# A change to a kernel

A Trainium2 kernel in raw Bass. Each change is traced through the code before it is run; then its result is given, and at the end why.

## The inputs

From the reference program:

~~~python
kernel_name = 'mk_adaln_d1_jaxref_r8_17d791'
~~~

The reference program's inputs, by name, type and shape:

~~~text
L0_attn_hidden: float32 [8, 256, 256]
L0_attn_W_pack: float32 [256, 4096]
L0_attn_W_o: float32 [2048, 256]
L0_attn_conv_k: float32 [8, 2]
L0_attn_conv_v: float32 [8, 2]
L0_ffn_w_norm: float32 [256]
L0_ffn_w_router: float32 [256, 32]
L0_ffn_w_gate: float32 [32, 256, 176]
L0_ffn_w_up: float32 [32, 256, 176]
L0_ffn_w_down: float32 [32, 176, 256]
L0_ffn_sw_gate: float32 [256, 704]
L0_ffn_sw_up: float32 [256, 704]
L0_ffn_sw_down: float32 [704, 256]
L0_ffn_w_shared_gate: float32 [256, 1]
L0_c: float32 [8, 256]
L0_wmod: float32 [256, 1536]
~~~

## The kernel

This version passes the check below. Parts that the changes do not touch are left out, as marked.

~~~python
from contextlib import ExitStack
import concourse.bass as bass
from concourse import mybir
F32 = mybir.dt.float32
F32R = mybir.dt.float32r
I32 = mybir.dt.int32
ALU = mybir.AluOpType
ACT = mybir.ActivationFunctionType
AXX = mybir.AxisListType.X
PN = 128
B, S, H = 8, 256, 256
HC = H // PN
NH, NKV, HD = 16, 8, 128
E, TOPK, F, CAP = 32, 4, 176, 128
FH = F // 2
FS = 704
FT = -(-FS // PN)
NPAIR = B // 2
LAST = NPAIR - 1
TOK = 2 * S
TT = TOK // PN
GROUPS = NKV
UNITS = 4 * GROUPS
# ... lines 24 to 30 left out
RING = 8
HALF = RING // 2
# ... lines 33 to 35 left out
WC = QKV // 8
W_FREE = NU - UNITS // 2
# ... lines 38 to 43 stand in the diff
    ctx = ExitStack()
    with ctx:
        def sb(name, shape, dt=F32, where=ctx):
            return where.enter_context(nc.sbuf_tensor(name, shape, dt))
# ... lines 48 to 55 stand in the diff
        cosT = sb("cosT", [PN, S])
        sinT = sb("sinT", [PN, S])
        mask = sb("mask", [PN, 3 * PN])
        ident = sb("ident", [PN, PN])
# ... lines 60 to 62 left out
        wnorm = sb("wnorm", [PN, H])
        cwk = sb("cwk", [PN, 2 * NKV])
        cwv = sb("cwv", [PN, 2 * NKV])
        modT = sb("modT", [PN, 4, B])
        scT = sb("scT", [PN, HC, B])
# ... lines 68 to 75 stand in the diff
        att = ExitStack()
        hT_hi = sb("hT_hi", [PN, 2, HC, TOK], F32R, att)
        hT_lo = sb("hT_lo", [PN, 2, HC, TOK], F32R, att)
        hst = sb("hst", [PN, HC, TOK], F32, att)
        qsw = sb("qsw", [PN, NQSW, TOK], F32, att)
# ... lines 81 to 106 left out
        mod = sb("mod", [B, 4 * H], F32, mods)
        gabs = sb("gabs", [B, H], F32, mods)
        gsgn = sb("gsgn", [B, H], F32, mods)
        mods.close()
        xnT_hi = sb("xnT_hi", [PN, HC, TOK], F32R, att)
# ... lines 112 to 118 stand in the diff
        rms = sb("rms", [PN, 3, TT], F32, att)
        zz = sb("zz", [PN, TT, E + TOPK], F32, att)
        top8 = sb("top8", [PN, TT, 8], F32, att)
        key8 = sb("key8", [PN, TT, 8], F32, att)
        red = sb("red", [PN, 4, TT], F32, att)
        ex = sb("ex", [PN, TT, E], F32, att)
        chosen = sb("chosen", [PN, TT, E], F32, att)
# ... lines 126 to 136 stand in the diff
            w_hi[j] = sb(f"w_hi{j}", [PN, HC, WC], F32R, proj_w)
            raws = ExitStack()
            wraw[j] = sb(f"wraw{j}", [PN, HC, WC], F32, raws)
            raws.close()
            w_lo[j] = sb(f"w_lo{j}", [PN, HC, WC], F32R, proj_w)
        proj_w.close()
        exps = ExitStack()
        sw_hi = sb("sw_hi", [PN, HC, 2 * FS], F32R, exps)
        sw_stack = ExitStack()
# ... lines 146 to 153 stand in the diff
        xs_lo = sb("xs_lo", [PN, 2, HC, TOK], F32R)
        hs = sb("hs", [PN, FT, TOK])
# ... lines 156 to 171 stand in the diff
        U = [bank("U0"), bank("U1"), bank("U2")]
        OUT = [bank("OUT0"), bank("OUT1")]
        XB = bank("XB")
        SC = (U[0], U[1])
        PT = (U[2], OUT[0])
        YE = (OUT[1], XB)
# ... lines 178 to 184 left out
        ld_c, ld_ident, ld_wm, ld_xin, ld_xres, ld_bcm = sem("ld_c"), sem("ld_ident"), sem("ld_wm"), sem("ld_xin"), sem("ld_xres"), sem("ld_bcm")
        ld_wmr, ld_const, ld_wr, ld_wo = sem("ld_wmr"), sem("ld_const"), sem("ld_wr"), sem("ld_wo")
        ld_w = [sem(f"ld_w{j}") for j in range(8)]
        st_mod, st_zero, st_base, st_xnt, st_scat = sem("st_mod"), sem("st_zero"), sem("st_base"), sem("st_xnt"), sem("st_scat")
        silu_done, sct_ps, sct_done, mod_ps, rows_done, mod_done, modt_ps, modt_done = (
            sem(n) for n in ("silu_done", "sct_ps", "sct_done", "mod_ps", "rows_done", "mod_done", "modt_ps", "modt_done"))
        w_hi_done, w_lo_done, wr_hi_done, wr_lo_done, fills = (
            sem(n) for n in ("w_hi_done", "w_lo_done", "wr_hi_done", "wr_lo_done", "fills"))
        dve_own, act_own, pool_own = sem("dve_own"), sem("act_own"), sem("pool_own")
        var1, std1_done, xhat_done, ht_ps, ht_used, h_hi_done, h_lo_done = (
            sem(n) for n in ("var1", "std1_done", "xhat_done", "ht_ps", "ht_used", "h_hi_done", "h_lo_done"))
        pj_ps, pj_act, pj_dve, t2_done, rope_done, k0_done, kc_done, vt_ps, vn_done = (
            sem(n) for n in ("pj_ps", "pj_act", "pj_dve", "t2_done", "rope_done", "k0_done", "kc_done", "vt_ps", "vn_done"))
        sc_ps, sneg_done, exp_done, rinv_done, norm_done, pt_ps, pt_done, pv_ps, ot_done = (
# ... lines 199 to 216 stand in the diff
        sw_hi_done, sw_lo_done, sh_ps, sg2_done, hs_done, dn_ps, shrow_done = (
            sem(n) for n in ("sw_hi_done", "sw_lo_done", "sh_ps", "sg2_done", "hs_done", "dn_ps", "shrow_done"))
# ... lines 219 to 233 left out
        def rows(ap, row):
            return ap[bass.ds(row, PN), :]
# ... lines 236 to 255 left out
        def _(sp):
            sp.dma_start(c_sb[:, :], c_in).then_inc(ld_c, 16)
            sp.dma_start(ident[:, :], ident_t).then_inc(ld_ident, 16)
# ... lines 259 to 268 left out
                w_load(j)
            sp.dma_start(wo[:, :, :], w_o.rearrange("(n p) h -> p n h", p=PN)).then_inc(ld_wo, 16)
# ... lines 271 to 278 stand in the diff
            next_x(1)
            sp.wait_ge(mod_done, 1)
            sp.dma_start(mod_d, mod[:, :]).then_inc(st_mod, 16)
            sp.wait_ge(st_mod, 16)
            def pair_loads(p):
                if p > 0:
                    sp.wait_ge(base_done, 2 * p)
                for b in range(2):
                    sp.dma_start(bcm[:, b, :], mod_d[2 * p + b:2 * p + b + 1, :].rearrange("a n -> (a n)")
                                 .partition_broadcast(PN)).then_inc(ld_bcm, 16)
                sp.dma_start(xres[:, :, :], x_pair(p)).then_inc(ld_xres, 16)
            def pair_stores(p):
                sp.wait_ge(base_done, 2 * p + 2)
                sp.dma_start(base_d[bass.ds(p * TOK, TOK), :].rearrange("(t p) h -> p t h", p=PN), h2[:, :, :]).then_inc(st_base, 16)
                sp.wait_ge(xnt_hi_done, 2 * p + 2)
                sp.wait_ge(xnt_lo_done, 2 * p + 2)
# ... lines 295 to 304 stand in the diff
                if p == NPAIR - 2:
                    sp.wait_ge(pj_ps, W_FREE)
                    for n, src in enumerate((sw_gate, sw_up)):
                        sp.dma_start(swraw[:, :, n * FS:(n + 1) * FS], src.rearrange("(c p) f -> p c f", p=PN)).then_inc(ld_sw, 16)
                pair_stores(p)
                pair_loads(p + 1)
            def shared_inputs(q):
                for dst, part in ((xs_hi, 0), (xs_lo, 1)):
                    sp.dma_start(dst[:, q % 2, :, :].bitcast(F32), xnt_d[q, :, part, :, :]).then_inc(ld_xs[q % 2], 16)
            sp.wait_ge(pj_ps, NU)
# ... lines 315 to 375 stand in the diff
        def _(act):
            own = Chain(act, act_own)
# ... lines 378 to 381 left out
            for dst, src in ((mask[:, :], mask_t), (tri[:, :], tri_t),
# ... lines 383 to 385 left out
                act.dma_start(dst, src).then_inc(ld_const, 16)
# ... lines 387 to 398 left out
            def prepare_hi(p, c):
                act.wait_ge(ht_used, HC * p + (c + 1))
                if p > 1:
                    act.wait_ge(pj_ps, UNITS * (p - 1))
# ... lines 403 to 532 left out
            def shared_rows(q, t):
                act.wait_ge(dn_ps, TT * q + (t + 1))
                act.activation(shrow[:, TT * q + t, :], DN[t % 2][:, 0:H], ACT.Copy, scale=sgate[:, q, t:t + 1]).then_inc(shrow_done, 1)
            def expert_slot(n):
                if 0 <= n - 1 < E:
                    act.wait_ge(gu_ps, n)
                    if n - 1 >= 2:
                        act.wait_ge(hh_done, n - 2)
                    act.activation(sgl[:, (n - 1) % 2, :], SC[(n - 1) % 2][:, 0:F], ACT.Silu).then_inc(sgl_done, 1)
                if 0 <= n - 2 < E:
                    act.wait_ge(hh_ps, n - 1)
                    if n - 2 >= 2:
                        act.wait_ge(ye_ps, n - 3)
                    act.activation(hhT[:, (n - 2) % 2, :], PT[(n - 2) % 2][0:FH, 0:2 * PN], ACT.Copy).then_inc(hht_done, 1)
# ... lines 547 to 568 left out
            for q in range(2, NPAIR):
                for f in range(FT):
                    silu_of(q, f)
# ... lines 572 to 587 stand in the diff
                n = rope_number(m)
                pool.wait_ge(pj_act, m + 1)
                pool.tensor_tensor(pair3(qsw[:, n % NQSW, :]), pair3(qsw[:, n % NQSW, :]), both(sinT[:, :]),
                                   ALU.mult).then_inc(t2_done, 1)
                pool.wait_ge(t2_done, n + 1)
                pool.wait_ge(pj_dve, m + 1)
# ... lines 594 to 609 stand in the diff
                pool.wait_ge(yg_done, 2 * p + (b + 1))
                pool.tensor_tensor(xres[:, t, :], xres[:, t, :], yg[:, b, :, :], ALU.add).then_inc(x1_done, 1)
            def of_rows(b, part):
                return bcm[:, b, part * H:(part + 1) * H].unsqueeze(1).broadcast_to([PN, 2, H])
            def post_base(p, b):
                h = h2[:, 2 * b:2 * b + 2, :]
                pool.wait_ge(xn_done, 2 * p + (b + 1))
                own(pool.tensor_tensor(h, h, of_rows(b, 3), ALU.mult))
                pool.tensor_tensor(h, h, xres[:, 2 * b:2 * b + 2, :], ALU.add).then_inc(base_done, 1)
# ... lines 619 to 628 stand in the diff
                p, l = post_step(n)
                if p >= 0 and n < NU:
                    if l == 3:
                        post_x1(p, 0)
# ... lines 633 to 668 stand in the diff
                return gball[:, 2 * q:2 * q + 2, :].unsqueeze(2).broadcast_to([PN, 2, 2, H])
            def batches(ap):
                return ap.rearrange("p (b t) h -> p b t h", b=2)
            def with_shared(q):
                rows_q = shrow[:, TT * q:TT * (q + 1), :]
# ... lines 674 to 682 stand in the diff
                if e == 4:
                    pool.wait_ge(ld_gb, 16)
# ... lines 685 to 700 stand in the diff
            combine(1)
            combine(2)
        @block.vector
        def _(dve):
            own = Chain(dve, dve_own)
            dve.wait_ge(sct_ps, 1)
            dve.tensor_copy(scT[:, :, :], U[0][:, 0:HC * B].rearrange("p (c b) -> p c b", b=B)).then_inc(sct_done, 1)
            def mod_features():
# ... lines 709 to 711 left out
                dve.tensor_scalar(modT[:, 2:4, :], by_k[:, 2:4, :], 1.0, None, ALU.add).then_inc(modt_done, 1)
# ... lines 713 to 739 left out
            def project(m):
# ... lines 741 to 743 left out
                if r == 2:
                    if G >= 1:
                        dve.wait_ge(vt_ps, G)
                    dve.scalar_tensor_tensor(pair3(vT[:, :]), pair3(PJ[m % 2][:, :]), cwv[:, 2 * g + 1:2 * g + 2],
                                             v0[:, :, 0:S], ALU.mult, ALU.add).then_inc(pj_dve, 1)
                    return
                dve.tensor_tensor(pair3(rope_buffer(m)), pair3(PJ[m % 2][:, :]), both(cosT[:, :]), ALU.mult).then_inc(pj_dve, 1)
            def k_conv(G):
                g = G % GROUPS
                dve.wait_ge(k0_done, G + 1)
                dve.scalar_tensor_tensor(pair3(kc[:, G % 2, :]), pair3(kr[:, :]), cwk[:, 2 * g + 1:2 * g + 2],
                                         k0[:, :, 0:S], ALU.mult, ALU.add).then_inc(kc_done, 1)
# ... lines 756 to 769 left out
            def head_out(n):
                dve.wait_ge(pv_ps, n + 1)
                dve.tensor_copy(oT[:, n % NOT, :], U[n % 3][:, 0:S]).then_inc(ot_done, 1)
# ... lines 773 to 777 left out
            def post_gate(p, b):
# ... lines 779 to 781 left out
                dve.tensor_tensor(yg[:, b, :, :], OUT[b][:, :].rearrange("p (t h) -> p t h", h=H),
                                  bcm[:, b, 0:H].unsqueeze(1).broadcast_to([PN, 2, H]), ALU.mult).then_inc(yg_done, 1)
            def last_x1(b):
                t = slice(2 * b, 2 * b + 2)
                if b == 0:
                    dve.wait_ge(ld_xres, 16 * NPAIR)
                dve.wait_ge(yg_done, 2 * LAST + (b + 1))
                dve.tensor_tensor(xres[:, t, :], xres[:, t, :], yg[:, b, :, :], ALU.add).then_inc(x1_done, 1)
# ... lines 790 to 797 left out
            def post_h2(p, b):
# ... lines 799 to 806 left out
                for t in range(2 * b, 2 * b + 2):
                    last = dve.scalar_tensor_tensor(h2[:, t, :], h2[:, t, :], std2[:, 1, t:t + 1], bcm[:, b, H:2 * H],
                                                    ALU.mult, ALU.add)
                last.then_inc(h2_done, 1)
            def post_xn(p, b):
                if b == 0:
                    dve.wait_ge(rms_done, p + 1)
# ... lines 814 to 821 stand in the diff
                dve.wait_ge(xnt_hi_done, 2 * p + (b + 1))
                cols = slice(b * S, (b + 1) * S)
                dve.tensor_tensor(xnT_lo[:, :, cols], xnt_bank(p, b)[:, :].rearrange("p (c s) -> p c s", c=HC),
                                  xnT_hi[:, :, cols].bitcast(F32), ALU.subtract).then_inc(xnt_lo_done, 1)
            def post_logits(p):
                logits = XB[:, 0:TT * LCOL].rearrange("p (t c) -> p t c", c=LCOL)[:, :, 0:E]
                dve.wait_ge(lg_ps, p + 1)
                own(dve.tensor_reduce(red[:, 0, :], logits, AXX, ALU.max))
                own(dve.tensor_tensor(zz[:, :, 0:E], logits, red[:, 0, :].unsqueeze(2).broadcast_to([PN, TT, E]), ALU.subtract))
                dve.tensor_scalar(zz[:, :, 0:E], zz[:, :, 0:E], PROB_FLOOR, None, ALU.max).then_inc(z_done, 1)
            def post_choice(p):
                dve.wait_ge(z_done, p + 1)
# ... lines 834 to 842 stand in the diff
                own(dve.tensor_scalar(chosen[:, :, :], zz2[:, :, 0:E], TAKEN / 2, None, ALU.is_lt))
                for t in range(1, TT):
                    last = dve.tensor_tensor(carry[:, t, :], carry[:, t - 1, :], chosen[:, t - 1, :], ALU.add)
                    if t + 1 < TT:
                        own(last)
                last.then_inc(chosen_done, 1)
            def post_probs(p):
# ... lines 850 to 856 stand in the diff
                dve.wait_ge(pos_ps, p + 1)
                pos = XB[:, 256:256 + TT * E].rearrange("p (t e) -> p t e", e=E)
                own(dve.scalar_tensor_tensor(kept[:, :, :], pos, float(CAP), chosen[:, :, :], ALU.is_lt, ALU.mult))
                dve.scalar_tensor_tensor(key[:, :, :], pos, float(E), slot_id[:, :].unsqueeze(1).broadcast_to([PN, TT, E]),
                                         ALU.mult, ALU.add).then_inc(pos_used, 1)
                dve.wait_ge(pos_used, p + 1)
                own(dve.tensor_tensor(key[:, :, :], key[:, :, :], kept[:, :, :], ALU.mult))
            def post_keys(p):
# ... lines 865 to 885 stand in the diff
                if n == 2:
                    dve.wait_ge(rows_done, 1)
# ... lines 888 to 890 left out
                if n == 6:
                    dve.tensor_scalar(mod[:, 2 * H:3 * H], mod[:, 2 * H:3 * H], 1.0, None, ALU.add).then_inc(mod_done, 1)
# ... lines 893 to 900 left out
            def hooks(n):
# ... lines 902 to 910 left out
                if p >= 0:
# ... lines 912 to 927 left out
                        post_slots(p)
                    if l == 24:
# ... lines 930 to 939 stand in the diff
                dve.wait_ge(sw_hi_done, k + 1)
                dve.tensor_tensor(sw_lo[:, :, k * SWC:(k + 1) * SWC], swraw[:, :, k * SWC:(k + 1) * SWC],
# ... lines 942 to 948 left out
            for c in range(HC):
# ... lines 950 to 956 stand in the diff
                    scores(n)
# ... lines 958 to 969 left out
            def hidden(q, f):
# ... lines 971 to 974 left out
                dve.tensor_tensor(hs[0:fw, f, :], gu_banks(q, f)[1][0:fw, :], sg2[0:fw, f % 2, :], ALU.mult).then_inc(hs_done, 1)
# ... lines 976 to 991 left out
            post_xnt(LAST, 0)
# ... lines 993 to 1003 stand in the diff
                if n < E:
                    dve.wait_ge(xe_ps, n + 1)
# ... lines 1006 to 1011 stand in the diff
                        dve.wait_ge(hh_ps, n - 2)
                    dve.tensor_tensor(hh[:, (n - 1) % 2, :], SC[(n - 1) % 2][:, F:2 * F], sgl[:, (n - 1) % 2, :],
                                      ALU.mult).then_inc(hh_done, 1)
# ... lines 1015 to 1040 stand in the diff
                    else:
                        own(last)
            def shared_rows(q, t):
                dve.wait_ge(dn_ps, TT * q + (t + 1))
                dve.scalar_tensor_tensor(shrow[:, TT * q + t, :], DN[t % 2][:, 0:H], sgate[:, q, t:t + 1],
                                         gball[:, 2 * q + t // 2, :], ALU.mult, ALU.mult).then_inc(shrow_done, 1)
            for n in range(E + 3):
                expert_slot(n)
            dve.wait_ge(ld_gb, 16)
# ... lines 1050 to 1056 left out
                if 1 <= f <= TT:
                    combine(LAST, f - 1)
# ... lines 1059 to 1065 stand in the diff
            def halves(out_ap, pieces, hi_lo):
                (w1, w2), (x1, x2) = hi_lo
                steps = [(c, a, b_) for c in range(pieces) for a, b_ in ((w1, x1), (w1, x2), (w2, x1))]
                for n, (c, a, b_) in enumerate(steps):
# ... lines 1070 to 1090 left out
            def project(m):
                p, l = divmod(m, UNITS)
                j, at = divmod(head_of(l) * HD, WC)
# ... lines 1094 to 1104 left out
            def scores(n):
# ... lines 1106 to 1115 left out
                pe.matmul(U[n % 3][:, PN:3 * PN], q[:, PN:S], k, start=True, stop=True).then_inc(sc_ps, 1)
            def v_transpose(G):
# ... lines 1118 to 1123 left out
                if g == 4 and p > 0:
                    pe.wait_ge(xnt_lo_done, 2 * p - 1)
                if g == 5 and p > 0:
                    pe.wait_ge(xnt_lo_done, 2 * p)
                if g == 6 and p > 0:
                    pe.wait_ge(pos_used, p)
# ... lines 1130 to 1137 left out
            def weighted_v(n):
# ... lines 1139 to 1145 left out
                pe.matmul(o[:, PN:S], v[:, PN:S], pT[:, n % 2, S:S + PN], start=False, stop=True).then_inc(pv_ps, 1)
# ... lines 1147 to 1157 left out
            def post_xnt(p, b):
                pe.wait_ge(xn_done, 2 * p + (b + 1))
                if b == 1 and p < LAST:
                    pe.wait_ge(xnt_lo_done, 2 * p + 1)
# ... lines 1162 to 1167 left out
                last.then_inc(xnt_ps, 1)
            def post_logits(p):
                pe.wait_ge(xnt_lo_done, 2 * p + 2)
# ... lines 1171 to 1174 left out
                                   (lambda c: wr_hi[:, c, :], lambda c: wr_lo[:, c, :])))
                last.then_inc(lg_ps, 1)
# ... lines 1177 to 1183 stand in the diff
                last = pe.matmul(pos, tri[:, :], chosen[:, :, :].rearrange("p t e -> p (t e)"), start=False, stop=True)
                last.then_inc(pos_ps, 1)
# ... lines 1186 to 1235 left out
            for n in STEPS:
# ... lines 1237 to 1239 left out
                if n == UNITS:
                    pe.wait_ge(wr_lo_done, 1)
                    pe.wait_ge(fills, 6)
# ... lines 1243 to 1266 left out
            def expert_slot(n):
                if n < E:
                    if n % 2 == 0:
                        pe.wait_ge(ld_xe[(n // 2) % HALF], 16 * (n // RING + 1))
# ... lines 1271 to 1287 stand in the diff
                    e = n - 2
                    pe.wait_ge(hh_done, e + 1)
# ... lines 1290 to 1300 stand in the diff
                        last = pe.matmul(YE[e % 2][:, 0:H], hhT[:, e % 2, c * PN:(c + 1) * PN], wd[:, i, c, :],
                                         start=(c == 0), stop=(c == 1))
                    last.then_inc(ye_ps, 1)
# ... lines 1304 to 1308 left out
            pe.wait_ge(yg_done, 2 * NPAIR)
            post_xnt(LAST, 1)
            pe.wait_ge(ld_swd, 32)
# ... lines 1312 to 1321 left out
            pe.wait_ge(pos_used, NPAIR)
# ... lines 1323 to 1326 left out
            pe.wait_ge(ye_done, E)
# ... lines 1328 to 1348 left out
def kernel(**inputs):
# ... lines 1350 to 1356 left out
    for n, a in enumerate(host):
# ... lines 1358 to 1361 left out
        args.append(nc.dram_tensor(name, a.shape, _mybir.dt.from_np(a.dtype), kind="ExternalInput").ap())
# ... lines 1363 to 1366 left out
~~~

## The check

Each version is built for the chip and then run in the instruction-level simulator with its race detector on. The run must end, and the outputs must be finite and agree with the reference within bounds. A version can fail by a data race, a semaphore race, a deadlock, NaN or inf, wrong values, a read of memory that it has not written, or a refusal by the build. The simulator fills memory that was never written with NaN and refuses most reads of bytes that still belong to an earlier tile.

## Change 1, to the kernel above

~~~diff
--- before.py
+++ after.py
@@ -38,6 +38,8 @@
 SW_PARTS = 4
 SWC = 2 * FS // SW_PARTS
 NSUM = 3
+ROW = H + E + 1
+TOKEN = H + E
 NQSW, NOT = 3, 4
 def adaln_block(nc, x, w_pack, w_o, conv_k, conv_v, w_norm, w_router, w_gate, w_up, w_down, sw_gate, sw_up,
                 sw_down, w_sgate, c_in, wmod, cos_t, sin_t, mask_t, ident_t, tri_t, ebase_t, out):
@@ -48,8 +50,7 @@
         def sem(name):
             return ctx.enter_context(nc.semaphore(name))
         mod_d = nc.dram_tensor("mod_rows", [B, 4 * H], F32, kind="Internal").ap()
-        slots_d = nc.dram_tensor("slot_rows", [E * CAP, H], F32, kind="Internal").ap()
-        meta_d = nc.dram_tensor("slot_meta", [CAP * E, 2], F32, kind="Internal").ap()
+        slots_d = nc.dram_tensor("slot_rows", [E * CAP, ROW], F32, kind="Internal").ap()
         acc_d = [nc.dram_tensor(f"expert_sum{i}", [B * S + PN, H], F32, kind="Internal").ap() for i in range(NSUM)]
         base_d = nc.dram_tensor("residual_rows", [B * S, H], F32, kind="Internal").ap()
         xnt_d = nc.dram_tensor("xn_transposed", [NPAIR, PN, 2, HC, TOK], F32, kind="Internal").ap()
@@ -68,8 +69,10 @@
         wr = sb("wr", [PN, HC, E + 2])
         wr_hi = sb("wr_hi", [PN, HC, E + 2], F32R)
         wr_lo = sb("wr_lo", [PN, HC, E + 2], F32R)
-        meta = sb("meta", [PN, NPAIR, TT * TOPK, 2])
-        empty = sb("empty", [PN, E, 2])
+        blank = sb("blank", [PN, ROW])
+        blank_no = sb("blank_no", [PN, 1], I32)
+        token_no = sb("token_no", [PN, NPAIR * TT], I32)
+        token = sb("token", [PN, NPAIR, TT])
         slot_id = sb("slot_id", [PN, E])
         sgate = sb("sgate", [PN, NPAIR, TT])
         carry = sb("carry", [PN, TT + 1, E])
@@ -112,7 +115,7 @@
         xnT_lo = sb("xnT_lo", [PN, HC, TOK], F32R, att)
         yg = sb("yg", [PN, 2, 2, H], F32, att)
         h2 = sb("h2", [PN, TT, H], F32, att)
-        xn = sb("xn", [PN, TT, H], F32, att)
+        xn = sb("xn", [PN, TT, ROW], F32, att)
         st2 = sb("st2", [PN, TT, 6], F32, att)
         mv2 = sb("mv2", [PN, TT, 2], F32, att)
         std2 = sb("std2", [PN, 2, TT], F32, att)
@@ -126,11 +129,8 @@
         key = sb("key", [PN, TT, E], F32, att)
         late = sb("late", [PN, TT, TOPK], F32, att)
         sidx = sb("sidx", [PN, TT * TOPK], I32, att)
-        before_eq = ExitStack()
-        zz2 = sb("zz2", [PN, TT, E + TOPK], F32, before_eq)
-        kept = sb("kept", [PN, TT, E], F32, before_eq)
-        before_eq.close()
-        eq = sb("eq", [PN, TT, TOPK, E], F32, att)
+        zz2 = sb("zz2", [PN, TT, E + TOPK], F32, att)
+        kept = sb("kept", [PN, TT, E], F32, att)
         proj_w = ExitStack()
         w_hi, w_lo, wraw = {}, {}, {}
         for j in W_ORDER:
@@ -146,8 +146,11 @@
         swraw = sb("swraw", [PN, HC, 2 * FS], F32, sw_stack)
         sw_stack.close()
         sw_lo = sb("sw_lo", [PN, HC, 2 * FS], F32R, exps)
-        wgu = sb("wgu", [PN, RING, HC, 2 * F], F32, exps)
-        wd = sb("wd", [FH, RING, 2, H], F32, exps)
+        rings = ExitStack()
+        wgu = sb("wgu", [PN, RING, 2, HC, F], F32, rings)
+        wd = sb("wd", [FH, RING, 2, H], F32, rings)
+        rings.close()
+        late_sums = sb("late_sums", [PN, NPAIR - 1, NSUM, TT, H], F32, exps)
         exps.close()
         att.close()
         xs_hi = sb("xs_hi", [PN, 2, HC, TOK], F32R)
@@ -156,16 +159,19 @@
         sg2 = sb("sg2", [PN, 2, TOK])
         swd = sb("swd", [PN, FT, H])
         shrow = sb("shrow", [PN, NPAIR * TT, H])
-        xe = sb("xe", [PN, RING, H])
+        xe = sb("xe", [PN, RING, ROW])
         xeT = sb("xeT", [PN, 2, H])
         sgl = sb("sgl", [PN, 2, F])
         hh = sb("hh", [PN, 2, F])
         hhT = sb("hhT", [FH, 2, 2 * PN])
         ye = sb("ye", [PN, RING, H])
-        smeta = sb("smeta", [PN, E, 2])
+        slot_w = sb("slot_w", [PN, E])
+        slot_token = sb("slot_token", [PN, E], I32)
         gball = sb("gball", [PN, B, H])
-        sums = sb("sums", [PN, 2, NSUM, TT, H])
-        fin = sb("fin", [PN, 2, TT, H])
+        fin = sb("fin", [PN, NPAIR, TT, H])
+        first_sums = sb("first_sums", [PN, NSUM, TT, H])
+        def sums(q, i):
+            return first_sums[:, i, :, :] if q == 0 else late_sums[:, q - 1, i, :, :]
         def bank(name):
             return ctx.enter_context(nc.psum_tensor(name, [PN, 512], F32))
         PJ = [bank("PJ0"), bank("PJ1")]
@@ -199,18 +205,19 @@
             sem(n) for n in ("sc_ps", "sneg_done", "exp_done", "rinv_done", "norm_done", "pt_ps", "pt_done", "pv_ps", "ot_done"))
         y_ps, yg_done, x1_done, var2, std2_done, h2_done, rms_done, xn_done, base_done = (
             sem(n) for n in ("y_ps", "yg_done", "x1_done", "var2", "std2_done", "h2_done", "rms_done", "xn_done", "base_done"))
-        xnt_ps, xnt_hi_done, xnt_lo_done, lg_ps, z_done, ex_done, chosen_done, pos_ps, pos_used, route_done, wsel_done = (
-            sem(n) for n in ("xnt_ps", "xnt_hi_done", "xnt_lo_done", "lg_ps", "z_done", "ex_done", "chosen_done", "pos_ps", "pos_used", "route_done", "wsel_done"))
-        ld_e = [sem(f"ld_e{i}") for i in range(HALF)]
+        xnt_ps, xnt_hi_done, xnt_lo_done, lg_ps, z_done, ex_done, chosen_done, pos_ps, pos_used, route_done, probs_done, carried = (
+            sem(n) for n in ("xnt_ps", "xnt_hi_done", "xnt_lo_done", "lg_ps", "z_done", "ex_done", "chosen_done", "pos_ps", "pos_used", "route_done", "probs_done", "carried"))
+        ld_gu = [sem(f"ld_gu{i}") for i in range(HALF)]
+        ld_wd = [sem(f"ld_wd{i}") for i in range(HALF)]
         ld_xe = [sem(f"ld_xe{i}") for i in range(HALF)]
-        xe_ps, xe_done, gu_ps, sgl_done, hh_done, hh_ps, hht_done, ye_ps, ye_done = (
-            sem(n) for n in ("xe_ps", "xe_done", "gu_ps", "sgl_done", "hh_done", "hh_ps", "hht_done", "ye_ps", "ye_done"))
-        ld_sw, ld_swd, ld_gb, ld_meta = sem("ld_sw"), sem("ld_swd"), sem("ld_gb"), sem("ld_meta")
+        xe_ps, xe_done, told, gu_ps, sgl_done, hh_done, hh_ps, hht_done, ye_ps, ye_done = (
+            sem(n) for n in ("xe_ps", "xe_done", "told", "gu_ps", "sgl_done", "hh_done", "hh_ps", "hht_done", "ye_ps", "ye_done"))
+        ld_sw, ld_swd, ld_gb = sem("ld_sw"), sem("ld_swd"), sem("ld_gb")
         ld_xs = [sem("ld_xs0"), sem("ld_xs1")]
-        ld_bas = [sem("ld_bas0"), sem("ld_bas1")]
-        ld_sums = [sem("ld_sums0"), sem("ld_sums1")]
+        ld_bas = [sem(f"ld_bas{q}") for q in range(NPAIR)]
+        ld_sums = [sem(f"ld_sums{q}") for q in range(NPAIR)]
         st_acc = [sem(f"st_acc{i}") for i in range(NSUM)]
-        st_meta, st_empty, st_accz = sem("st_meta"), sem("st_empty"), sem("st_accz")
+        st_accz = sem("st_accz")
         gated, based = sem("gated"), sem("based")
         st_out = [sem("st_out0"), sem("st_out1")]
         fin_done = [sem(f"fin_done{q}") for q in range(NPAIR)]
@@ -271,8 +278,8 @@
             sp.wait_ge(fills, 4)
             sp.dma_start(wr[:, :, 0:E], w_router.rearrange("(c p) e -> p c e", p=PN)).then_inc(ld_wr, 16)
             sp.dma_start(wr[:, :, E:E + 1], w_sgate.rearrange("(c p) e -> p c e", p=PN), allow_slow_non_contiguous=True).then_inc(ld_wr, 16)
-            sp.dma_start(slots_d.rearrange("(a p) h -> p a h", p=PN),
-                         eq[:, 0:2, :, :].rearrange("p t k e -> p (t k e)").unsqueeze(1).broadcast_to([PN, E, H])).then_inc(st_zero, 16)
+            sp.wait_ge(fills, 9)
+            sp.dma_start(slots_d.rearrange("(s e) h -> s e h", e=E), blank[:, :].unsqueeze(1).broadcast_to([PN, E, ROW])).then_inc(st_zero, 16)
             def next_x(p):
                 sp.wait_ge(ht_ps, HC * p)
                 sp.dma_start(xin[:, :, :], x_pair(p)).then_inc(ld_xin, 16)
@@ -295,10 +302,9 @@
                 for part, src in ((0, xnT_hi), (1, xnT_lo)):
                     sp.dma_start(xnt_d[p, :, part, :, :], src[:, :, :].bitcast(F32)).then_inc(st_xnt, 16)
             pair_loads(0)
-            sp.dma_start(meta_d.rearrange("(s e) c -> s (e c)", e=E), empty[:, :, :].rearrange("p e c -> p (e c)")).then_inc(st_empty, 16)
             for d in acc_d:
                 sp.dma_start(d.rearrange("(a p) h -> p a h", p=PN),
-                             eq[:, 0:2, :, :].rearrange("p t k e -> p (t k e)").unsqueeze(1).broadcast_to([PN, B * S // PN + 1, H])).then_inc(st_accz, 16)
+                             blank[:, 0:H].unsqueeze(1).broadcast_to([PN, B * S // PN + 1, H])).then_inc(st_accz, 16)
             for p in range(NPAIR - 1):
                 if p + 2 < NPAIR:
                     next_x(p + 2)
@@ -315,61 +321,61 @@
             sp.wait_ge(st_xnt, 32 * 2)
             shared_inputs(0)
             shared_inputs(1)
-            def expert_weights(e, i):
+            def gate_up_weights(e, i):
                 two = slice(2 * i, 2 * i + 2)
-                for dst, src in ((wgu[:, two, :, 0:F], w_gate), (wgu[:, two, :, F:2 * F], w_up)):
-                    sp.dma_start(dst.rearrange("p e c f -> p (e c) f"),
-                                 src[bass.ds(e, 2), :, :].rearrange("a (c p) f -> p (a c) f", p=PN)).then_inc(ld_e[i], 16)
-                sp.dma_start(wd[:, two, :, :].rearrange("p e c h -> p (e c) h"),
-                             w_down[bass.ds(e, 2), :, :].rearrange("a (c p) h -> p (a c) h", p=FH)).then_inc(ld_e[i], 16)
+                for g, src in enumerate((w_gate, w_up)):
+                    sp.dma_start(wgu[:, two, g, :, :].rearrange("p e c f -> p e (c f)"),
+                                 src[bass.ds(e, 2), :, :].rearrange("a (p c) f -> p a (c f)", p=PN)).then_inc(ld_gu[i], 16)
+            def down_weights(e, i):
+                two = slice(2 * i, 2 * i + 2)
+                sp.dma_start(wd[:, two, :, :].rearrange("p e c h -> p e (c h)"),
+                             w_down[bass.ds(e, 2), :, :].rearrange("a (p c) h -> p a (c h)", p=FH)).then_inc(ld_wd[i], 16)
             sp.wait_ge(y_ps, 2 * NPAIR)
             sp.dma_start(swd[:, 0:FT - 1, :], sw_down[0:(FT - 1) * PN, :].rearrange("(t p) h -> p t h", p=PN)).then_inc(ld_swd, 16)
             sp.dma_start(swd[0:FS - (FT - 1) * PN, FT - 1, :], sw_down[(FT - 1) * PN:FS, :]).then_inc(ld_swd, 16)
             for i in range(HALF):
                 sp.wait_ge(sh_ps, i + 2)
-                expert_weights(2 * i, i)
+                gate_up_weights(2 * i, i)
+                down_weights(2 * i, i)
             pair_stores(LAST)
             sp.wait_ge(sh_ps, FT)
             shared_inputs(2)
             def slot_rows(e, i):
                 sp.dma_start(xe[:, 2 * i:2 * i + 2, :], slots_d.rearrange("(s e) h -> s e h", e=E)[:, e:e + 2, :]).then_inc(ld_xe[i], 16)
             def residual(q):
-                sp.dma_start(fin[:, q % 2, :, :], base_d[q * TOK:(q + 1) * TOK, :].rearrange("(t p) h -> p t h", p=PN)).then_inc(ld_bas[q % 2], 16)
+                sp.dma_start(fin[:, q, :, :], base_d[q * TOK:(q + 1) * TOK, :].rearrange("(t p) h -> p t h", p=PN)).then_inc(ld_bas[q], 16)
             sp.wait_ge(st_base, 16 * NPAIR)
+            sp.wait_ge(st_xnt, 32 * NPAIR)
+            sp.dma_start(gball[:, :, :], mod_d[:, 3 * H:4 * H].partition_broadcast(PN)).then_inc(ld_gb, 16)
+            for q in range(NPAIR):
+                residual(q)
             sp.wait_ge(st_scat, 16 * NPAIR * TT * TOPK)
             for i in range(HALF):
                 slot_rows(2 * i, i)
-            sp.wait_ge(st_meta, 16 * NPAIR * TT * TOPK)
-            sp.dma_start(smeta[:, :, :].rearrange("p e c -> p (e c)"), meta_d.rearrange("(s e) c -> s (e c)", e=E)).then_inc(ld_meta, 16)
-            sp.dma_start(gball[:, :, :], mod_d[:, 3 * H:4 * H].partition_broadcast(PN)).then_inc(ld_gb, 16)
-            residual(0)
-            residual(1)
             sp.wait_ge(sh_ps, 2 * FT)
-            sp.wait_ge(st_xnt, 32 * NPAIR)
             shared_inputs(3)
             for e in range(RING, E, 2):
+                i = (e // 2) % HALF
+                sp.wait_ge(xe_ps, e + 2 - RING)
+                sp.wait_ge(told, (e - RING) // 2 + 1)
+                slot_rows(e, i)
+                sp.wait_ge(gu_ps, e + 2 - RING)
+                gate_up_weights(e, i)
                 sp.wait_ge(ye_ps, e + 2 - RING)
-                slot_rows(e, (e // 2) % HALF)
-                expert_weights(e, (e // 2) % HALF)
+                down_weights(e, i)
             for i in range(NSUM):
                 sp.wait_ge(st_acc[i], 16 * len(range(i, E, NSUM)))
-            def expert_sums(q):
+            for q in range(NPAIR):
                 for i in range(NSUM):
-                    sp.dma_start(sums[:, q % 2, i, :, :], acc_d[i][q * TOK:(q + 1) * TOK, :].rearrange("(t p) h -> p t h", p=PN)).then_inc(ld_sums[q % 2], 16)
-            expert_sums(0)
-            expert_sums(1)
+                    sp.dma_start(sums(q, i), acc_d[i][q * TOK:(q + 1) * TOK, :].rearrange("(t p) h -> p t h", p=PN)).then_inc(ld_sums[q], 16)
             for q in range(NPAIR):
                 if q < LAST:
                     sp.wait_ge(fin_done[q], 1)
-                    sp.dma_start(out[q * TOK:(q + 1) * TOK, :].rearrange("(t p) h -> p t h", p=PN), fin[:, q % 2, :, :]).then_inc(st_out[q % 2], 16)
+                    sp.dma_start(out[q * TOK:(q + 1) * TOK, :].rearrange("(t p) h -> p t h", p=PN), fin[:, q, :, :]).then_inc(st_out[q % 2], 16)
                 else:
                     for t in range(TT):
                         sp.wait_ge(fin_done[q], t + 1)
-                        sp.dma_start(rows(out, q * TOK + t * PN), fin[:, q % 2, t, :]).then_inc(st_out[q % 2], 16)
-                if q + 2 < NPAIR:
-                    expert_sums(q + 2)
-                    sp.wait_ge(st_out[q % 2], 16)
-                    residual(q + 2)
+                        sp.dma_start(rows(out, q * TOK + t * PN), fin[:, q, t, :]).then_inc(st_out[q % 2], 16)
             sp.wait_ge(st_out[0], 16 * 2)
             sp.wait_ge(st_out[1], 16 * (1 + TT))
         @block.scalar
@@ -572,16 +578,17 @@
         @block.gpsimd
         def _(pool):
             own = Chain(pool, pool_own)
-            pool.memset(eq[:, :, :, :], 0.0).then_inc(fills, 1)
+            pool.memset(blank[:, :], 0.0).then_inc(fills, 1)
             pool.memset(wr[:, :, :], 0.0).then_inc(fills, 1)
             pool.memset(k0[:, :, 0:1], 0.0).then_inc(fills, 1)
             pool.memset(v0[:, :, 0:1], 0.0).then_inc(fills, 1)
             pool.memset(ones[:, :], 1.0).then_inc(fills, 1)
             pool.memset(carry[:, :, :], 0.0).then_inc(fills, 1)
-            pool.memset(empty[:, :, :], 0.0).then_inc(fills, 1)
-            pool.wait_ge(fills, 7)
-            pool.iota(empty[:, :, 1:2].bitcast(I32), [[0, E]], base=B * S, channel_multiplier=1).then_inc(fills, 1)
-            pool.iota(meta[:, :, :, 1:2].bitcast(I32), [[PN, NPAIR * TT], [0, TOPK]], base=0, channel_multiplier=1).then_inc(fills, 1)
+            pool.iota(blank_no[:, :], [[0, 1]], base=B * S, channel_multiplier=1).then_inc(fills, 1)
+            pool.iota(token_no[:, :], [[PN, NPAIR * TT]], base=0, channel_multiplier=1).then_inc(fills, 1)
+            pool.wait_ge(fills, 8)
+            pool.tensor_copy(blank[:, TOKEN:TOKEN + 1], blank_no[:, :]).then_inc(fills, 1)
+            pool.tensor_copy(token[:, :, :].rearrange("p q t -> p (q t)"), token_no[:, :]).then_inc(fills, 1)
             def rope(m):
                 if m % 4 == 2:
                     return
@@ -594,16 +601,11 @@
                 pool.tensor_tensor(rope_buffer(m), rope_buffer(m), qsw[:, n % NQSW, :], ALU.add).then_inc(rope_done, 1)
             def scatter(p, c):
                 if c == 0:
+                    pool.wait_ge(probs_done, p + 1)
                     pool.wait_ge(route_done, p + 1)
                 pool.indirect_dma_start(out=slots_d, out_offset=bass.IndirectOffsetOnAxis(ap=sidx[:, c:c + 1], axis=0),
                                         in_=xn[:, c // TOPK, :], in_offset=None, bounds_check=E * CAP - 1,
                                         oob_is_err=False).then_inc(st_scat, 16)
-            def scatter_meta(p, c):
-                if c == 0:
-                    pool.wait_ge(wsel_done, p + 1)
-                pool.indirect_dma_start(out=meta_d, out_offset=bass.IndirectOffsetOnAxis(ap=sidx[:, c:c + 1], axis=0),
-                                        in_=meta[:, p, c, :], in_offset=None, bounds_check=E * CAP - 1,
-                                        oob_is_err=False).then_inc(st_meta, 16)
             def post_x1(p, b):
                 t = slice(2 * b, 2 * b + 2)
                 pool.wait_ge(ld_xres, 16 * (p + 1))
@@ -619,10 +621,10 @@
             FIRST_SCATTER = 26
             SCATTERS = {}
             at, c = FIRST_SCATTER, 0
-            while c < 2 * TT * TOPK:
+            while c < TT * TOPK:
                 for _ in range(2 if at % 4 == 3 and at % UNITS not in (3, 15, 19) else 1):
-                    if c < 2 * TT * TOPK:
-                        SCATTERS.setdefault(at, []).append((scatter, c) if c < TT * TOPK else (scatter_meta, c - TT * TOPK))
+                    if c < TT * TOPK:
+                        SCATTERS.setdefault(at, []).append(c)
                         c += 1
                 at += 1
             def hooks(n):
@@ -633,36 +635,33 @@
                         post_x1(p, 1)
                     if l in (15, 19):
                         post_base(p, (l - 15) // 4)
-                for store, c in SCATTERS.get(l, ()):
+                for c in SCATTERS.get(l, ()):
                     if p >= 0:
-                        store(p, c)
-                for store, c in SCATTERS.get(l + UNITS, ()):
+                        scatter(p, c)
+                for c in SCATTERS.get(l + UNITS, ()):
                     if p >= 1:
-                        store(p - 1, c)
+                        scatter(p - 1, c)
             pool.wait_ge(ld_const, 128)
             for n in STEPS:
                 if 0 <= n + 3 < NU:
                     rope(n + 3)
                 if n == UNITS:
                     pool.wait_ge(st_zero, 16)
-                    pool.wait_ge(st_empty, 16)
                 if 0 <= n < NU:
                     hooks(n)
             for l in sorted(SCATTERS):
                 if l >= UNITS:
-                    for store, c in SCATTERS[l]:
-                        store(LAST - 1, c)
+                    for c in SCATTERS[l]:
+                        scatter(LAST - 1, c)
             post_base(LAST, 0)
             post_base(LAST, 1)
             for c in range(TT * TOPK):
                 scatter(LAST, c)
-            for c in range(TT * TOPK):
-                scatter_meta(LAST, c)
             def add_rows(e):
                 pool.wait_ge(ye_done, e + 1)
                 if e >= NSUM:
                     pool.wait_ge(st_acc[e % NSUM], 16 * (e // NSUM))
-                pool.indirect_dma_start(out=acc_d[e % NSUM], out_offset=bass.IndirectOffsetOnAxis(ap=smeta[:, e, 1:2].bitcast(I32), axis=0),
+                pool.indirect_dma_start(out=acc_d[e % NSUM], out_offset=bass.IndirectOffsetOnAxis(ap=slot_token[:, e:e + 1], axis=0),
                                         in_=ye[:, e % RING, :], in_offset=None, bounds_check=B * S + PN - 1,
                                         oob_is_err=True, compute_op=ALU.add).then_inc(st_acc[e % NSUM], 16)
             def gate_of(q):
@@ -674,9 +673,8 @@
                 pool.wait_ge(shrow_done, TT * (q + 1))
                 pool.tensor_tensor(batches(rows_q), batches(rows_q), gate_of(q), ALU.mult).then_inc(gated, 1)
                 pool.wait_ge(gated, q + 1)
-                pool.wait_ge(ld_bas[q % 2], 16 * (q // 2 + 1))
-                pool.tensor_tensor(fin[:, q % 2, :, :], fin[:, q % 2, :, :], rows_q, ALU.add).then_inc(based, 1)
-            pool.wait_ge(ld_meta, 16)
+                pool.wait_ge(ld_bas[q], 16)
+                pool.tensor_tensor(fin[:, q, :, :], fin[:, q, :, :], rows_q, ALU.add).then_inc(based, 1)
             pool.wait_ge(st_accz, 16 * NSUM)
             for e in range(E):
                 add_rows(e)
@@ -685,16 +683,16 @@
                 if e in (4, 12):
                     with_shared((e - 4) // 8)
             def combine(q):
-                a = sums[:, q % 2, 0, :, :]
-                pool.wait_ge(ld_sums[q % 2], 16 * NSUM * (q // 2 + 1))
+                a = sums(q, 0)
+                pool.wait_ge(ld_sums[q], 16 * NSUM)
                 for i in range(1, NSUM):
-                    own(pool.tensor_tensor(a, a, sums[:, q % 2, i, :, :], ALU.add))
+                    own(pool.tensor_tensor(a, a, sums(q, i), ALU.add))
                 own(pool.tensor_tensor(batches(a), batches(a), gate_of(q), ALU.mult))
-                f = fin[:, q % 2, :, :]
+                f = fin[:, q, :, :]
                 if q == 1:
                     pool.tensor_tensor(f, f, a, ALU.add).then_inc(fin_done[q], 1)
                 else:
-                    pool.wait_ge(ld_bas[q % 2], 16 * (q // 2 + 1))
+                    pool.wait_ge(ld_bas[q], 16)
                     own(pool.tensor_tensor(f, f, a, ALU.add))
                     pool.wait_ge(shrow_done, TT * (q + 1))
                     pool.tensor_tensor(f, f, shrow[:, TT * q:TT * (q + 1), :], ALU.add).then_inc(fin_done[q], 1)
@@ -814,8 +812,9 @@
                     own(dve.reciprocal(rms[:, 2, :], rms[:, 1, :]))
                     if p > 0:
                         dve.wait_ge(st_scat, 16 * TT * TOPK * p)
+                    dve.tensor_copy(xn[:, :, TOKEN:TOKEN + 1], token[:, p, :].unsqueeze(2))
                 for t in range(2 * b, 2 * b + 2):
-                    last = dve.scalar_tensor_tensor(xn[:, t, :], h2[:, t, :], rms[:, 2, t:t + 1], wnorm[:, :],
+                    last = dve.scalar_tensor_tensor(xn[:, t, 0:H], h2[:, t, :], rms[:, 2, t:t + 1], wnorm[:, :],
                                                     ALU.mult, ALU.mult)
                 last.then_inc(xn_done, 1)
             def post_xnt(p, b):
@@ -834,9 +833,6 @@
                 for t in range(TT):
                     last = dve.max(top8[:, t, :], zz[:, t, :])
                 own(last)
-                if p == 0:
-                    dve.wait_ge(st_zero, 16)
-                    dve.wait_ge(st_accz, 16 * NSUM)
                 for t in range(TT):
                     last = dve.match_replace(zz2[:, t, :], top8[:, t, :], zz[:, t, :], TAKEN)
                 own(last)
@@ -850,7 +846,7 @@
                 dve.wait_ge(ex_done, p + 1)
                 own(dve.tensor_reduce(red[:, 1, :], ex[:, :, :], AXX, ALU.add))
                 own(dve.reciprocal(red[:, 3, :], red[:, 1, :]))
-                own(dve.tensor_tensor(ex[:, :, :], ex[:, :, :], red[:, 3, :].unsqueeze(2).broadcast_to([PN, TT, E]), ALU.mult))
+                dve.tensor_tensor(xn[:, :, H:H + E], ex[:, :, :], red[:, 3, :].unsqueeze(2).broadcast_to([PN, TT, E]), ALU.mult).then_inc(probs_done, 1)
                 own(dve.tensor_scalar(red[:, 2, :], red[:, 2, :], 1.0, None, ALU.add))
                 dve.reciprocal(sgate[:, p, :], red[:, 2, :])
             def post_slots(p):
@@ -865,21 +861,11 @@
                 for t in range(TT):
                     last = dve.max(key8[:, t, :], key[:, t, :])
                 own(last)
-                if p > 0:
-                    dve.wait_ge(st_meta, 16 * TT * TOPK * p)
                 own(dve.tensor_scalar(late[:, :, :], key8[:, :, 0:TOPK], 0.0, float(SKIP), ALU.is_equal, ALU.mult))
                 dve.scalar_tensor_tensor(sidx[:, :].rearrange("p (t k) -> p t k", k=TOPK), key8[:, :, 0:TOPK], -1.0,
                                          late[:, :, :], ALU.add, ALU.add).then_inc(route_done, 1)
-            def post_pick(p):
-                own(dve.tensor_tensor(ex[:, :, :], ex[:, :, :], kept[:, :, :], ALU.mult))
-                own(dve.tensor_tensor(eq[:, :, :, :], key[:, :, :].unsqueeze(2).broadcast_to([PN, TT, TOPK, E]),
-                                      key8[:, :, 0:TOPK].unsqueeze(3).broadcast_to([PN, TT, TOPK, E]), ALU.is_equal))
-            def post_weights(p):
-                own(dve.tensor_tensor(eq[:, :, :, :], eq[:, :, :, :],
-                                      ex[:, :, :].unsqueeze(2).broadcast_to([PN, TT, TOPK, E]), ALU.mult))
-                own(dve.tensor_reduce(meta[:, p, :, 0:1].rearrange("p (t k) o -> p t (k o)", k=TOPK),
-                                      eq[:, :, :, :], AXX, ALU.add))
-                dve.tensor_tensor(carry[:, 0, :], carry[:, TT - 1, :], chosen[:, TT - 1, :], ALU.add).then_inc(wsel_done, 1)
+            def post_carry(p):
+                dve.tensor_tensor(carry[:, 0, :], carry[:, TT - 1, :], chosen[:, TT - 1, :], ALU.add).then_inc(carried, 1)
             def first_pair(n):
                 if n % 2 == 1 and n < 10:
                     w_low(W_FIRST + n // 2)
@@ -930,10 +916,7 @@
                         post_probs(p)
                     if l == 25:
                         post_keys(p)
-                    if l == 26:
-                        post_pick(p)
-                    if l == 27:
-                        post_weights(p)
+                        post_carry(p)
                 if p == LAST - 1 and l in (16, 19, 20, 28):
                     shared_low((16, 19, 20, 28).index(l))
             def shared_low(k):
@@ -950,7 +933,7 @@
                 prepare_lo(0, c)
             for n in range(1, W_FIRST):
                 w_low(n)
-            dve.wait_ge(fills, 9)
+            dve.wait_ge(fills, 10)
             dve.wait_ge(ld_const, 128)
             for n in STEPS:
                 if 0 <= n < NU:
@@ -993,11 +976,9 @@
             post_xnt(LAST, 1)
             post_logits(LAST)
             post_choice(LAST)
+            post_probs(LAST)
             post_slots(LAST)
             post_keys(LAST)
-            post_probs(LAST)
-            post_pick(LAST)
-            post_weights(LAST)
             for f in range(FT):
                 hidden(1, f)
             def expert_slot(n):
@@ -1006,6 +987,13 @@
                     if n >= 2:
                         dve.wait_ge(gu_ps, n - 1)
                     dve.tensor_copy(xeT[:, n % 2, :], PJ[n % 2][:, 0:H]).then_inc(xe_done, 1)
+                    if n % 2 == 0:
+                        i = n % RING
+                        flat = xe[:, :, :].rearrange("p i r -> p (i r)")
+                        at = i * ROW + H + n
+                        dve.wait_ge(ld_xe[i // 2], 16 * (n // RING + 1))
+                        dve.tensor_copy(slot_w[:, n:n + 2], flat[:, at:at + ROW + 2:ROW + 1])
+                        dve.tensor_copy(slot_token[:, n:n + 2], xe[:, i:i + 2, TOKEN]).then_inc(told, 1)
                 if 0 <= n - 1 < E:
                     dve.wait_ge(sgl_done, n)
                     if n - 1 >= 2:
@@ -1015,26 +1003,25 @@
                 if 0 <= n - 3 < E:
                     e = n - 3
                     dve.wait_ge(ye_ps, e + 1)
-                    if e == 0:
-                        dve.wait_ge(ld_meta, 16)
+                    dve.wait_ge(told, e // 2 + 1)
                     if e >= RING:
                         dve.wait_ge(st_acc[(e - RING) % NSUM], 16 * ((e - RING) // NSUM + 1))
-                    dve.tensor_scalar(ye[:, e % RING, :], YE[e % 2][:, 0:H], smeta[:, e, 0:1], None, ALU.mult).then_inc(ye_done, 1)
+                    dve.tensor_scalar(ye[:, e % RING, :], YE[e % 2][:, 0:H], slot_w[:, e:e + 1], None, ALU.mult).then_inc(ye_done, 1)
             def combine(q, step):
-                a = sums[:, q % 2, 0, :, :]
+                a = sums(q, 0)
                 if step < NSUM - 1:
                     if step == 0:
-                        dve.wait_ge(ld_sums[q % 2], 16 * NSUM * (q // 2 + 1))
-                    own(dve.tensor_tensor(a, a, sums[:, q % 2, step + 1, :, :], ALU.add))
+                        dve.wait_ge(ld_sums[q], 16 * NSUM)
+                    own(dve.tensor_tensor(a, a, sums(q, step + 1), ALU.add))
                 elif step == NSUM - 1:
                     a4 = a.rearrange("p (b t) h -> p b t h", b=2)
                     own(dve.tensor_tensor(a4, a4, gball[:, 2 * q:2 * q + 2, :].unsqueeze(2).broadcast_to([PN, 2, 2, H]), ALU.mult))
                 else:
-                    f = fin[:, q % 2, :, :]
+                    f = fin[:, q, :, :]
                     if q == 0:
                         dve.wait_ge(based, 1)
                     else:
-                        dve.wait_ge(ld_bas[q % 2], 16 * (q // 2 + 1))
+                        dve.wait_ge(ld_bas[q], 16)
                     last = dve.tensor_tensor(f, f, a, ALU.add)
                     if q == 0:
                         last.then_inc(fin_done[0], 1)
@@ -1059,7 +1046,7 @@
             for t in range(TT):
                 shared_rows(LAST, t)
                 dve.wait_ge(shrow_done, TT * LAST + (t + 1))
-                dve.tensor_tensor(fin[:, LAST % 2, t, :], fin[:, LAST % 2, t, :], shrow[:, TT * LAST + t, :],
+                dve.tensor_tensor(fin[:, LAST, t, :], fin[:, LAST, t, :], shrow[:, TT * LAST + t, :],
                                   ALU.add).then_inc(fin_done[LAST], 1)
         @block.tensor
         def _(pe):
@@ -1177,7 +1164,7 @@
             def post_prefix(p):
                 pe.wait_ge(chosen_done, p + 1)
                 if p > 0:
-                    pe.wait_ge(wsel_done, p)
+                    pe.wait_ge(carried, p)
                 pe.wait_ge(ex_done, p + 1)
                 pos = XB[:, 256:256 + TT * E]
                 pe.matmul(pos, ones[:, :], carry[:, 0:TT, :].rearrange("p t e -> p (t e)"), start=True, stop=False)
@@ -1271,17 +1258,17 @@
                     if n >= 2:
                         pe.wait_ge(xe_done, n - 1)
                     for c in range(HC):
-                        last = pe.transpose(PJ[n % 2][:, c * PN:(c + 1) * PN], xe[:, n % RING, c * PN:(c + 1) * PN], ident[:, :])
+                        last = pe.transpose(PJ[n % 2][:, c * PN:(c + 1) * PN], xe[:, n % RING, c:H:HC], ident[:, :])
                     last.then_inc(xe_ps, 1)
                 if 0 <= n - 1 < E:
                     e, i = n - 1, (n - 1) % RING
                     pe.wait_ge(xe_done, e + 1)
                     if e % 2 == 0:
-                        pe.wait_ge(ld_e[i // 2], 48 * (e // RING + 1))
+                        pe.wait_ge(ld_gu[i // 2], 32 * (e // RING + 1))
                     if e >= 2:
                         pe.wait_ge(hh_done, e - 1)
                     for c in range(HC):
-                        last = pe.matmul(SC[e % 2][:, 0:2 * F], xeT[:, e % 2, c * PN:(c + 1) * PN], wgu[:, i, c, :],
+                        last = pe.matmul(SC[e % 2][:, 0:2 * F].rearrange("p (g f) -> p g f", g=2), xeT[:, e % 2, c * PN:(c + 1) * PN], wgu[:, i, :, c, :],
                                          start=(c == 0), stop=(c == HC - 1))
                     last.then_inc(gu_ps, 1)
                 if 0 <= n - 2 < E:
@@ -1290,11 +1277,13 @@
                     if e >= 2:
                         pe.wait_ge(hht_done, e - 1)
                     for c in range(2):
-                        last = pe.transpose(PT[e % 2][0:FH, c * PN:(c + 1) * PN], hh[:, e % 2, c * FH:(c + 1) * FH], ident[:, :])
+                        last = pe.transpose(PT[e % 2][0:FH, c * PN:(c + 1) * PN], hh[:, e % 2, c:F:2], ident[:, :])
                     last.then_inc(hh_ps, 1)
                 if 0 <= n - 3 < E:
                     e, i = n - 3, (n - 3) % RING
                     pe.wait_ge(hht_done, e + 1)
+                    if e % 2 == 0:
+                        pe.wait_ge(ld_wd[i // 2], 16 * (e // RING + 1))
                     if e >= 2:
                         pe.wait_ge(ye_done, e - 1)
                     for c in range(2):
~~~

### Trace

1. Hunks in order.
 - Constants: ROW = 256+32+1 = 289, TOKEN = 288.
 - slots_d widens to ROW; meta_d goes.
 - meta and empty become blank, blank_no, token_no, token.
 - xn widens to ROW; eq goes, and zz2 and kept no longer share its bytes.
 - wgu becomes [PN, 8, 2, 2, 176]; late_sums overlays the rings.
 - xe widens; slot_w and slot_token replace smeta; fin has four slots; first_sums follows it.
 - Semaphores: probs_done, carried, told, ld_gu, ld_wd, and one ld_bas and ld_sums per pair.
 - SP: the zero fill, earlier gball and residual loads, split weight loads, all sums at once.
 - Pool: fills, scatter, add_rows, combine.
 - DVE: token column, probabilities in xn, post_carry, the `told` copies.
 - PE: strided transposes, a 3-D matmul, new waits.

2. Fills. Six memsets and two iotas give 8, and `pool.wait_ge(fills, 8)` precedes the copies, which give 9 and 10. SP's `wait_ge(fills, 9)` needs the blank copy, the first issued after that wait on the same queue. The older waits at 4 and 6 still cover wr, k0, v0, ones and carry, since blank takes the place of eq as the first. DVE's wait of 10 covers token. Pool waits for nothing else before these, so SP cannot block here.

3. Zero fill. For slot s and expert e the row is s*32+e, filled from blank partition s: 288 zeros, then 2048+s. The accumulators have 2048+128 = 2176 rows, so blank rows land at 2048 to 2175, distinct within one expert's DMA. The Trainium skill's DMA page requires unique destination indices for accumulate scatters, and the layout meets that. The accumulators use `blank[:, 0:H]`, all zeros. Pool still has `wait_ge(st_zero, 16)` at n == UNITS and `wait_ge(st_accz, 16 * NSUM)` before add_rows. The removed DVE waits only protected eq's reuse as a zero source, and eq no longer exists.

4. Token column. token[p, q, t] = 128*(4q+t)+p, matching the accumulator row q*512+t*128+p. Could the write in post_xn hit a scatter of the previous pair? `dve.wait_ge(st_scat, 16 * TT * TOPK * p)` comes just before: 256 for p=1, 768 for p=3. The probabilities go into columns 256 to 287 later on the same engine, so that wait covers them too. Scatter waits `probs_done` and `route_done`; the token copy is earlier on DVE, whose queue is FIFO, with own-chain waits in between.

5. sidx. The removed `st_meta` wait protected sidx from the metadata scatter. Only the row scatters read it now, and the st_scat wait of step 4 precedes the next sidx write.

6. Scatter schedule by hand: position 26 takes 1, 27 takes 2, 28 to 30 take 3, 31 takes 2 (total 8), 32 to 34 take 3, 35 takes 1 (35 % 32 = 3 is excluded), 36 to 38 take 3, 39 takes 2: total 16. Probabilities are ready at 24 and keys at 25, so c == 0 at 26 meets its waits.

7. Carry. post_carry writes carry[0] after post_slots waited on `pos_ps`, so PE has read the old value. PE waits `carried` at p = 1..3, and pairs 0 to 2 each increment once. LAST runs no post_carry and nothing waits for a fourth.

8. LAST on DVE runs post_probs before post_slots. It waits ex_done = 4; PE's prefix already needs `ex_done, p + 1` before pos_ps. No new cycle arises.

9. Ring reuse. For e=8, SP needs xe_ps 2, told 1, gu_ps 2, ye_ps 2. DVE increments told in slot 0, after both xe copies are queued; PE reaches ye_ps 2 at slot 4 without expert 8. For e=30 the counts are 24, 12, 24, 24. PE expects ld_gu 32*(e//8+1), two DMAs per fill, and ld_wd 16*(e//8+1), one per fill. All agree.

10. Diagonal read: n=0 gives at=256 and then 546 = 289+257, which is xe[1, H+1]. n=14 has i=6: at = 1734+270 = 2004, then 2294 = 7*289+271. n=30: at=2020, stop 2311, inside 2312. The slot_token copy converts float to int32, exact below 2^24. The ye scale waits told e//2+1, and add_rows waits ye_done, which follows.

11. Layouts. wgu row p chunk c is h = 2p+c; the transpose takes `xe[:, n % RING, c:H:HC]`, the same h. wd row p chunk c is 2p+c, and `hh[:, e % 2, c:F:2]` has 88 columns = FH. The matmul output viewed [128, 2, 176] is 352 contiguous columns in one bank, gate first; the moving operand keeps partitions in dim 0. The readers' 0:F and F:2F still hold.

12. late_sums takes 3*3*4*256*4 = 36864 bytes over rings of 22528+16384 = 38912. Could PE still read the rings? SP waits every st_acc total, each add follows ye_done, and that follows ye_ps. Closed for all 32 experts. att shrinks: eq's 2048 goes, zz2 and kept add 1088, xn adds 528.

13. Early loads. gball and the four residuals are issued after st_base and st_xnt, but before `wait_ge(st_scat, 16 * NPAIR * TT * TOPK)`. After att closes, the later tiles reuse att's bytes. Offsets from xs_hi: shrow ends at 55296, xe 64544, ye 79648, gball 79904 to 88096, fin to 104480, first_sums to 116768. Which att tiles lie there? hT_hi to qsw end at 26624; the rest, up to xnT_hi, are in left-out lines 81 to 106. At this point h2, xres, bcm, yg and the attention tiles are finished through base_done and y_ps. xn, sidx, the routing tiles and PE's reads of xnT for LAST may be live. If xnT_hi starts below 104480, fin could race with the logits or scatters. The move of fin ahead of the late-loaded first_sums puts the early data lower, but no printed line settles the offset. This stays open.

14. Finish. DVE and Pool use ld_bas[q] 16 and ld_sums[q] 48, one fill each. fin slots are distinct, so the dropped store-then-reload waits have nothing to protect. st_out totals 32 and 80, as waited for.

15. Weighing. The counts, indices, layouts and semaphores close. The riskiest new access is the residual load into fin ahead of the scatter wait. `sp.wait_ge(st_base, 16 * NPAIR)` and `sp.wait_ge(st_xnt, 32 * NPAIR)` close it for the attention, residual and stored tiles; the position of the routing tiles is unseen. The forecast is a pass, with a data race on fin as the main alternative.

Verdict before the run: it passes the check (chance of passing: 63 in 100).

### Result

The version failed with a data race.

~~~text
RaceCondition: Single-core race (core 0)
WRITE(fin) without proper synchronization with prior op READ(xnT_hi) which is PE instruction #2284, but this WRITE is only synchronized with PE instructions through #2276. The current op is SDMA packets on HWDGE queue of SP (qSPDynamicHW) engines 0,1,2,3,4,5,6,7,8,9,10,11,12,13,14,15 (#72 on engine 0).
Prior Instruction I-9086 :  PE Matmult out=[dt.float32@XB_set:[[512, 128], [1, 34]]] in=[dt.float32r@wr_lo_set:[[68, 128], [1, 34]], dt.float32r@xnT_hi_set:[[1024, 128], [1, 128]]] start_tensor_calc=False stop_tensor_calc=False tile_size=(128, 128) tile_position=(0, 0) 
Current Instruction I-157 :  SP DMACopy out=[dt.float32@fin_set+1024:[[4096, 128], [256, 4], [1, 256]]] in=[dt.float32@residual_rows_set+131072:[[256, 128], [32768, 4], [1, 256]]] queue=qSPDynamicHW mode=Copy oob_is_err=True cce_op=AluOpType.bypass single_packet=False ant_dge_precooked=True  update:S[ld_bas1]+=16
~~~

## Trying a fix

Step 13 found it: the message's SP load of `fin` (`ld_bas1`) overlays `xnT_hi`. `st_xnt` follows PE's transposes, likely #2276, but not the LAST logits, likely #2284. Moving the residual loads ahead of the scatter wait exposed this; SP must wait for the fourth `lg_ps`.

~~~diff
--- before.py
+++ after.py
@@ -347,4 +347,5 @@
             sp.wait_ge(st_base, 16 * NPAIR)
             sp.wait_ge(st_xnt, 32 * NPAIR)
+            sp.wait_ge(lg_ps, NPAIR)
             sp.dma_start(gball[:, :, :], mod_d[:, 3 * H:4 * H].partition_broadcast(PN)).then_inc(ld_gb, 16)
             for q in range(NPAIR):
~~~

The logits are PE's last reads of `xnT_hi` and `xnT_lo`, and `lg_ps` rises once per pair on their final matmul, so 4 covers them. No new deadlock should arise: the later `st_scat` wait already requires those logits. If `xnT_hi` begins inside `fin` slot 1, `xn` begins at 108576 or later, beyond `fin`'s end at 104480, so live scatters stay clear. A fault hidden later in the expert phase is the main remaining risk. Chance of passing: 82 in 100.

The patched version passed the check.

The run confirms that the added wait removes the race and that nothing hid behind it; it was not made on a chip. The patch cures the fault, giving up only the overlap of the `gball` and residual loads with the last logits. "SP must wait for the fourth `lg_ps`" is too strong: `route_done` at `NPAIR` would also follow those logits. The wait could also stand after the `gball` load. The message's operands, `wr_lo` and `xnT_hi` into 34 columns of `XB`, mark #2284 as a matmul of the router logits; what #2276 is rests on left-out lines.

## Why change 1 failed

Accesses by different engines to shared bytes, one of them a write, must be ordered: that comes from the message, and the Trainium skill's overview calls unsynced concurrent access a real hazard. Before the change the loads stood behind SP's wait for all scatters. The last pair's scatters wait `route_done`, which DVE reaches only after `post_logits` has waited for PE's matmuls. A chip would be exposed: an early residual load could corrupt the router's input.

The trace in hindsight. Step 13 reached the right place and hazard, then left the matter open, and step 15 counted an open hazard as a pass. The printed waits bear out its remark that "PE's reads of xnT for LAST may be live"; only the offset was unseen. PE's `post_logits(LAST)` begins at `xnt_lo_done, 2 * p + 2`, the very event SP's stores also need, so neither `st_base` nor `st_xnt` follows it. The moved block lost the `st_scat` wait; the `st_meta` wait, which implied the same order, was deleted. That loss was visible in the diff, and with buffers placed after `att.close()` it made the race the likelier reading.

Step 15 also says the two waits "close it for the attention, residual and stored tiles". `xnT_hi` is a stored tile, and a finished store does not end PE's reads of it, so that sentence is false.

Step 13's remark that fin's place before `first_sums` "puts the early data lower" closed nothing.

Step 6 also has a slip that played no part in the failure: its counts reach 15 after position 38, and the guard `if c < TT * TOPK` lets position 39 take 1, not 2, for the total of 16.

To carry over. When a load is moved ahead of a wait and its destination is allocated after a closed stack, list every engine and DMA that may still read or write the old tiles and find, for each, a remaining wait that follows its last access.
